# A change to a kernel

A Trainium2 kernel in raw Bass. Each change is traced through the code before it is run; then its result is given, and at the end why.

## The inputs

From the reference program:

~~~python
kernel_name = 'mk_adj_preln_d2_adj_r2_3a23d5'
_drawn_inputs = setup_inputs
def setup_inputs(seed: int=0):
    np.random.seed(seed)
    _w = jnp.asarray
    def _rec_inputs():
        import jax
        import jax.numpy as jnp
        _gk = jax.random.key(seed)
        x = -0.000929 + 1 * jax.random.normal(jax.random.fold_in(_gk, 1), (4096, 128), jnp.float32)
        _a = jax.random.bernoulli(jax.random.fold_in(_gk, 2), 0.00390625, (4096, 4096))
        _a = jnp.logical_or(_a, jnp.eye(4096, dtype=bool))
        _af = _a.astype(jnp.float32)
        adj = _af
        return (x, adj)
    x, adj = _rec_inputs()
    def _L0_gnn_setup():
        import jax, jax.numpy as jnp
        import numpy as np
        N, DIN, DOUT = (4096, 128, 128)
        NEG = -9000000000000000.0
        ALPHA = 0.2
        key = jax.random.key(seed)
        kx, ka, kw, ks, kr = jax.random.split(key, 5)
        X = jax.random.normal(kx, (N, DIN), dtype=jnp.float32)
        A = (jax.random.uniform(ka, (N, N)) < 0.01).astype(jnp.float32)
        A = A.at[jnp.arange(N), jnp.arange(N)].set(1.0)
        lim_w = float(np.sqrt(6.0 / (DIN + DOUT)))
        W = jax.random.uniform(kw, (DOUT, DIN), jnp.float32, -lim_w, lim_w)
        b = jnp.zeros((DOUT,), jnp.float32)
        lim_a = float(np.sqrt(6.0 / (DOUT + 1)))
        a_s = jax.random.uniform(ks, (DOUT, 1), jnp.float32, -lim_a, lim_a)
        a_r = jax.random.uniform(kr, (DOUT, 1), jnp.float32, -lim_a, lim_a)
        return {'X': X, 'A': A, 'W': W, 'b': b, 'a_s': a_s, 'a_r': a_r}
    _L0_gnn_all = _L0_gnn_setup()
    _L0_gnn_in = {k: v for k, v in _L0_gnn_all.items() if k in ('W', 'b', 'a_s', 'a_r')}
    del _L0_gnn_all
    def _L1_gnn_setup():
        import jax, jax.numpy as jnp
        import numpy as np
        N, D = (4096, 128)
        EDGE_PROB = 0.005
        COS_EPS = 1e-08
        key = jax.random.key(seed)
        kx, ka = jax.random.split(key)
        x = jax.random.normal(kx, (N, D), dtype=jnp.float32)
        adj = (jax.random.uniform(ka, (N, N)) < EDGE_PROB).astype(jnp.float32)
        return {'t': jnp.float32(0.0), 'x': x, 'adj': adj, 'alpha': jnp.float32(0.5), 'beta': jnp.float32(1.0)}
    _L1_gnn_all = _L1_gnn_setup()
    _L1_gnn_in = {k: v for k, v in _L1_gnn_all.items() if k in ('t', 'alpha', 'beta')}
    del _L1_gnn_all
    return {'x': x, 'adj': adj, 'L0_gnn_W': _L0_gnn_in['W'], 'L0_gnn_b': _L0_gnn_in['b'], 'L0_gnn_a_s': _L0_gnn_in['a_s'], 'L0_gnn_a_r': _L0_gnn_in['a_r'], 'L1_gnn_t': _L1_gnn_in['t'], 'L1_gnn_alpha': _L1_gnn_in['alpha'], 'L1_gnn_beta': _L1_gnn_in['beta']}
def setup_inputs(seed=0):
    import zlib
    import numpy as np
    out = dict(_drawn_inputs(seed))
    spreads = {'L0_gnn_b': (0.0, 0.1)}
    factors = {}
    for name, (base, spread) in spreads.items():
        noise = np.random.default_rng([zlib.crc32(name.encode()), seed]).standard_normal(out[name].shape)
        drawn = base * np.exp(spread * noise) if base else spread * noise
        out[name] = jnp.asarray(drawn.astype(out[name].dtype))
    for name, factor in factors.items():
        out[name] = (out[name] * factor).astype(out[name].dtype)
    return out
~~~

## The kernel

This version passes the check below. Parts that the changes do not touch are left out, as marked.

~~~python
from contextlib import ExitStack
import concourse.bass as bass
from concourse import mybir
ALU = mybir.AluOpType
ACT = mybir.ActivationFunctionType
F32 = mybir.dt.float32
F16 = mybir.dt.float16
BF16 = mybir.dt.bfloat16
U8 = mybir.dt.uint8
U16 = mybir.dt.uint16
F8 = mybir.dt.float8e5
AX = mybir.AxisListType
P = 128
SLOPE = 0.2
# ... lines 15 to 18 left out
H_SCALE = 64.0
EDGE = 1.0
EDGE_F8 = 2.0 ** -16
Y_SCALE = 64.0
# ... lines 23 to 30 left out
def gat_then_cosine_diffusion(nc, x, adjT, WT, params, out):
    N, D = x.shape
    T = N // P
    CW = 1024
    C = N // CW
    R = CW // P
    HW = CW // 2
    RH = R // 2
    A = D + 1
    BK = 3
    NT = C * T
    LOADS = 6
# ... lines 43 to 48 left out
    BANKS = [(k, min(BK, R - BK * k)) for k in range((R + BK - 1) // BK)]
    def wait(engine, semaphore, value):
        if not (isinstance(value, int) and value <= 0):
            engine.wait_ge(semaphore, value)
    with ExitStack() as ctx:
        def sb(name, shape, dt=F32):
            return ctx.enter_context(nc.sbuf_tensor(name, shape, dt))
        def sem(name):
            return ctx.enter_context(nc.semaphore(name))
        adj8 = sb("adj8", [P, NT, CW], U8)
        stage = sb("stage", [P, 4, CW])
        cbuf = sb("cbuf", [P, T * A])
        gbuf = sb("gbuf", [P, T, 2 * A], F16)
        res = sb("res", [P, T, D])
        wt = sb("wt", [P, 2, CW])
        degs = sb("degs", [P, 2, HW], U16)
        degb = sb("degb", [P, CW], BF16)
        ident = sb("ident", [P, P])
        ones = sb("ones", [P, P])
# ... lines 68 to 73 left out
        rstd = sb("rstd", [P, T])
        dis = sb("dis", [P, T])
# ... lines 76 to 80 left out
        vj = sb("vj", [P, T])
        gj = sb("gj", [P, T])
        rden = sb("rden", [P, R])
        sc = sb("sc", [P, 16])
        (C_RMAX, C_RTOP, C_M8R, C_M2R, C_PBS, C_BAS, C_EMA, C_SIG, C_MSIG,
         C_BSC, C_NB, C_E0, C_AS, C_T, C_BND, C_TAU) = range(16)
        def col(k):
            return sc[:, k:k + 1]
# ... lines 89 to 94 left out
        SHIFT = 16
        cb = cbuf[:, SHIFT:SHIFT + N]
        h1 = cbuf[:, SHIFT:SHIFT + N].rearrange("p (t d) -> p t d", d=D)
        hp = cbuf[:, :].bitcast(F16)[:, 0:T * (2 * D + 1)].rearrange("p (t a) -> p t a", a=2 * D + 1)
        late = flat(adj8[:, NT - T:NT, :]).bitcast(F32)
        h0T = late[:, 0:T * D]
        h0 = late[:, T * D:2 * T * D].rearrange("p (t d) -> p t d", d=D)
        wt3 = stage[:, 3, :]
        wk = flat(adj8[:, NT - T - 4:NT - T, :]).bitcast(F32)
# ... lines 104 to 109 stand in the diff
        w_sb, as_sb, bc_sb = wk[:, 0:P], wk[:, P:2 * P], wk[:, 2 * P:3 * P]
        ar_as = wk[:, 3 * P:3 * P + 2]
        alpha, beta = wk[:, 3 * P + 2:3 * P + 3], wk[:, 3 * P + 3:3 * P + 4]
        brow = wk[:, 3 * P + 4:4 * P + 5]
        wtr = wk[:, 4 * P + 8:4 * P + 8 + A]
        ws_sb = wk[:, 6 * P:7 * P]
        adj_words = flat(adj8[:, :, :]).bitcast(I32).rearrange("p (n i) -> p n i", i=CW // 4)
# ... lines 117 to 119 left out
        fin = flat(stage[:, 2:4, :])[:, 0:R * A].rearrange("p (r a) -> p r a", a=A)
        hnT = flat(gbuf[:, :, :])[:, 0:2 * N].rearrange("p (k i) -> p k i", k=2)
        hn = flat(degs[:, :, :]).bitcast(F16).rearrange("p (k t d) -> p k t d", k=2, d=D)
        tot = degb[:, :].bitcast(F32)[:, 0:A]
        hparts = wt[:, 1, :].bitcast(F16).rearrange("p (k t d) -> p k t d", k=2, d=D)
        ps = ctx.enter_context(nc.psum_tensor("ps", [P, 8, 512], F32))
        def area(k):
            return flat(ps[:, 2 * k:2 * k + 2, :])
        def first_bank(c):
            return BK * (c % 2)
        def acc(fb, r, width):
            b, o = bank(r)
            return ps[:, fb + b, o:o + width]
        cbp = area(3)
        D_BANKS = ((0, 1), (2, 6))
        def deg_cols(fb):
            return ps[:, fb + 2, 260:260 + R]
        def accs(fb, k, n):
# ... lines 138 to 143 stand in the diff
        x_loaded = [sem(f"x_loaded{q}") for q in range(C)]
        w_loaded = sem("w_loaded")
        adj_loaded = [sem(f"adj_loaded{s}") for s in range(LOADS)]
        c_placed = sem("c_placed")
        consts_ready = sem("consts_ready")
# ... lines 149 to 152 left out
        wprod_kept = sem("wprod_kept")
        abs_ready = sem("abs_ready")
        l1_psum = sem("l1_psum")
        g_scaled = sem("g_scaled")
        g_step = sem("g_step")
        nmr_ready = sem("nmr_ready")
        h0_ready = [sem(f"h0_ready{q}") for q in range(C)]
        h0T_psum = sem("h0T_psum")
# ... lines 161 to 166 stand in the diff
        rmax_one = sem("rmax_one")
        rmax_all = sem("rmax_all")
        shift_ready = sem("shift_ready")
        vg_ready = sem("vg_ready")
        first_c = sem("first_c")
        c_step = sem("c_step")
        scal_ready = sem("scal_ready")
        g_ready = sem("g_ready")
        c_ready = sem("c_ready")
# ... lines 176 to 206 left out
        at = adjT.rearrange("(t p) (c i) -> c t p i", p=P, i=CW)
        POW_LN0 = [q + 1 for q in range(C)]
        def POW_DIS(c):
            return C + 2 * c + 1
        def POW_LN1(c):
            return C + 2 * c + 2
        POW_NORM = (3 * C + 1, 3 * C + 2)
# ... lines 214 to 220 stand in the diff
        block = ctx.enter_context(nc.Block())
        @block.sync
        def _(sp):
            sp.dma_start(par_sb, params).then_inc(w_loaded, 16)
            sp.dma_start(wtr[:, 0:D], WT).then_inc(w_loaded, 16)
            for q in range(C):
                sp.dma_start(res[:, q * R:(q + 1) * R, :], xt[:, q * R:(q + 1) * R, :]).then_inc(x_loaded[q], 16)
            for sub in range(2 * C):
                sp.wait_ge(hn_split, sub + 1)
                for k in range(2):
                    sp.dma_start_transpose(
                        hnT[:, k, sub * HW:(sub + 1) * HW].rearrange("p (t i) -> p t i", i=P),
                        hn[:, k, :, :].rearrange("p t d -> p (t d)")).then_inc(hnT_turned, 16)
            pieces = [(c * R, (c + 1) * R) for c in range(C - 1)] + [(T - R, T - RH), (T - RH, T)]
            for k, (t0, t1) in enumerate(pieces):
                sp.wait_ge(out_ready, k + 1)
                sp.dma_start(ot[:, t0:t1, :], res[:, t0:t1, :]).then_inc(stored, 16)
            sp.wait_ge(stored, 16 * len(pieces))
        @block.gpsimd
        def _(pool):
            pool.memset(ident[:, :], 0.0).then_inc(consts_ready, 1)
            pool.memset(half[:, :], -0.5).then_inc(consts_ready, 1)
            pool.memset(ones[:, :], 1.0).then_inc(consts_ready, 1)
# ... lines 244 to 247 left out
            pool.affine_select(out=ident[:, :], in_=ident[:, :], compare_op=ALU.not_equal, fill=1.0, base=0,
                               pattern=[[-1, P]], channel_multiplier=1).then_inc(consts_ready, 1)
            def power(answer, dst, src, w):
                pool.wait_ge(pow_asked, answer)
                nc.gpsimd.tensor_tensor(dst[:, w], pow_in[:, src, w], half[:, w], ALU.pow).then_inc(pow_done, 1)
            def load(m):
                if m >= LOADS:
                    pool.wait_ge(adj_loaded[m % LOADS], 16 * (m // LOADS))
                c, t = m // TP, 2 * (m % TP)
# ... lines 257 to 269 stand in the diff
                pool.wait_ge(g_step, 2 * part + 1)
                nc.gpsimd.tensor_copy(high, product).then_inc(g_step, 1)
                pool.wait_ge(g_step, 2 * part + 2)
                nc.gpsimd.tensor_tensor(gbuf[:, t0:t1, A:A + D], product, high, ALU.subtract).then_inc(g_ready, 1)
            def count_edges(c, k):
                m = c * TP + k
                wait_loaded(pool, m)
                if k == 1:
                    wait(pool, degb_ready, c)
# ... lines 279 to 282 left out
                nc.gpsimd.tensor_tensor(degw, before, adj_words[:, 2 * m:2 * m + 2, :], ALU.add).then_inc(count_step, 1)
            for c in range(C):
                for k in range(TP):
                    m = c * TP + k
                    if m + LOADS < NT // 2:
                        if m + LOADS == (NT - T - 25) // 2:
                            pool.wait_ge(s_psum, C)
# ... lines 290 to 298 stand in the diff
                        power(POW_DIS(c - 1), dis, 1, chunk_cols[c - 1])
                    if c >= 1 and k == 5:
                        power(POW_LN1(c - 1), rstd, 0, chunk_cols[c - 1])
            power(POW_DIS(C - 1), dis, 1, chunk_cols[C - 1])
            power(POW_LN1(C - 1), rstd, 0, chunk_cols[C - 1])
            power(POW_NORM[0], invn, 2, slice(0, T - R))
            power(POW_NORM[1], invn, 2, chunk_cols[C - 1])
        @block.scalar
        def _(act):
            def normalize(dst, t):
                return nc.scalar.activation(dst, res[:, t, :], ACT.Relu, bias=nmr[:, t:t + 1], scale=rstd[:, t:t + 1])
            act.wait_ge(w_loaded, 16 * 2)
            nc.scalar.activation(abs_w, wtr[:, 0:D], ACT.Abs).then_inc(abs_ready, 1)
            act.wait_ge(wprod_ready, 1)
            nc.scalar.activation(wtr[:, D:A], ps[:, 7, 128:129], ACT.Copy).then_inc(wprod_kept, 1)
            nc.scalar.activation(brow[:, D:A], ps[:, 7, 130:131], ACT.Copy).then_inc(wprod_kept, 1)
            nc.scalar.activation(col(C_BAS), ps[:, 7, 131:132], ACT.Copy).then_inc(wprod_kept, 1)
            nc.scalar.activation(ws_sb, ps[:, 7, 0:P], ACT.Copy).then_inc(wprod_kept, 1)
            nc.scalar.activation(col(C_EMA), alpha, ACT.Exp, scale=-1.0).then_inc(scal_ready, 1)
            def norm0(q):
                act.wait_ge(nmr_ready, q + 1)
                for t in range(q * R, (q + 1) * R):
# ... lines 321 to 338 stand in the diff
                nc.scalar.activation(c_full(q), c_full(q), ACT.Exp, scale=-1.0).then_inc(c_step, 1)
                act.wait_ge(c_step, 3 * q - 1)
# ... lines 341 to 357 stand in the diff
            for f, w in enumerate(halves_of):
# ... lines 359 to 367 stand in the diff
                    ins = normalize(h1[:, c * R + r, :], c * R + r)
                if R - 1 in rows:
                    ins.then_inc(h1_ready, 1)
            def dis_h(q, rows=range(R)):
                act.wait_ge(pow_done, POW_DIS(q))
                for r in rows:
                    t = q * R + r
                    ins = nc.scalar.activation(dh[:, t, 0, :], h1[:, t, :], ACT.Copy, scale=dis[:, t:t + 1])
                if R - 1 in rows:
                    ins.then_inc(dh_hi, 1)
            def squares(q):
# ... lines 379 to 381 left out
                squared = flat(ps[:, 1:3, :]) if q < C - 1 else area(2)
                for t in range(R):
                    ins = nc.scalar.activation(squared[:, t * D:(t + 1) * D], h1[:, q * R + t, :], ACT.Square,
                                               accum_out=ssq[:, q * R + t:q * R + t + 1])
                ins.then_inc(ssq_ready, 1)
            for c in range(C - 1):
                place_c(c + 1)
# ... lines 389 to 395 stand in the diff
                squares(q)
            def make_hn(c, hf):
                wait(act, hnT_turned, 32 * (2 * c + hf))
                for t in range(RH):
                    tile = c * R + hf * RH + t
                    ins = nc.scalar.activation(hn[:, 0, t, :], row(h1, tile), ACT.Copy, scale=invn[:, tile:tile + 1])
                ins.then_inc(hn_ready, 1)
            def high_hp(c):
                wait(act, hp_ready, c)
                nc.scalar.activation(hparts[:, 0, :, :], h1[:, bass.ds(c * R, R), :], ACT.Copy,
                                     scale=H_SCALE).then_inc(hp_hi, 1)
# ... lines 407 to 424 left out
            def expo(n, par):
                act.wait_ge(z_ready, n + 1)
                nc.scalar.activation(area(par), area(par), ACT.Exp, bias=col(C_NB),
                                     scale=col(C_BSC)).then_inc(q_ready, 1)
            def y_high(n, par):
                act.wait_ge(y_ready, n + 1)
                wait(act, y_used, n - 1)
                nc.scalar.activation(yp[:, par, 0, :], wt[:, par, :], ACT.Copy,
                                     scale=Y_SCALE).then_inc(yhi_ready, 1)
# ... lines 434 to 438 left out
            def keep_sums(c):
                wait(act, out_ready, c)
                for k, n in BANKS:
                    if k < len(BANKS) - 1:
                        act.wait_ge(sums_ready, c * (len(BANKS) - 1) + k + 1)
                    else:
                        act.wait_ge(y_used, (c + 1) * T)
                    nc.scalar.activation(fin[:, k * BK:k * BK + n, :], accs(4, k, n), ACT.Copy).then_inc(sums_kept, 1)
# ... lines 447 to 462 left out
        def _(pe):
            pe.wait_ge(w_loaded, 16 * 2)
            pe.matmul(ps[:, 7, 0:P], w_sb, as_sb, start=True, stop=True)
            pe.matmul(ps[:, 7, 128:129], w_sb, ar_as[:, 0:1], start=True, stop=True)
            pe.matmul(ps[:, 7, 130:132], bc_sb, ar_as, start=True, stop=True).then_inc(wprod_ready, 1)
            pe.wait_ge(consts_ready, 7)
            pe.wait_ge(abs_ready, 1)
            pe.matmul(ps[:, 6, 0:D], ones[:, :], abs_w, start=True, stop=True).then_inc(l1_psum, 1)
            def keep_clock(n, b):
                for _ in range(n):
# ... lines 473 to 519 stand in the diff
                    n = c * T + t
                    pe.wait_ge(p_ready, 2 * k0 + n + 1)
                    low, high = (halves(weights(n))[:, k, :] for k in range(HALVES))
                    G = row(gbuf, 2 * k0 + t)
                    for r in range(R):
                        w = slice(r * P, (r + 1) * P)
                        pe.matmul(acc(fb, r, A), high[:, w], G[:, 0:A],
                                  start=t == 0 and isinstance(k0, int) and r % BK == 0, stop=False,
                                  skip_group_check=True)
                        pe.matmul(acc(fb, r, A), high[:, w], G[:, A:2 * A], start=False, stop=False,
                                  skip_group_check=True)
                        mm = pe.matmul(acc(fb, r, A), low[:, w], G[:, 0:A], start=False, stop=False,
                                       skip_group_check=True)
                    mm.then_inc(p_used, 1)
# ... lines 534 to 536 left out
            def degrees(c):
                pe.wait_ge(degb_ready, c + 1)
                for r in range(R):
                    mm = pe.matmul(deg_cols(first_bank(c))[:, r:r + 1], degb[:, r * P:(r + 1) * P], onesb[:, 0:1],
                                   start=r == 0, stop=r == R - 1, skip_group_check=True)
                mm.then_inc(deg_psum, 1)
# ... lines 543 to 549 stand in the diff
                        attend(0, k)
                    for q in range(2, C):
                        pe.wait_ge(g_ready, q + 1)
                        attend_three(0, 4 + 3 * (q - 2))
                        pe.wait_ge(c_step, 3 * q - 5)
                        scores(q)
                    pe.wait_ge(g_ready, len(G_PARTS))
# ... lines 557 to 573 left out
            def diffuse(c, hf, t):
                if t % R == 0:
                    pe.wait_ge(dh_lo, t // R + 1)
                edges = adj8[:, c * T + t, hf * HW:(hf + 1) * HW].bitcast(F8)
                for r in range(RH):
                    mm = pe.matmul(ps[:, D_BANKS[hf][r // 2], (r % 2) * 2 * D:(r % 2 + 1) * 2 * D],
                                   edges[:, r * P:(r + 1) * P], dh[:, t, :, :].rearrange("p k d -> p (k d)"),
                                   start=t == 0 and r % 2 == 0, stop=t == T - 1, skip_group_check=True)
                if t == T - 1:
                    mm.then_inc(d_psum[hf], 1)
# ... lines 584 to 595 left out
            def cosine(c, t, n, par):
                wait(pe, y_ready, n - 1)
                if isinstance(n, int) and n < 2:
                    pe.wait_ge(d_free[par], C)
                for a, b in ((0, 0), (0, 1), (1, 0)):
                    for f in range(CW // 512):
                        mm = pe.matmul(ps[:, 2 * par + f, :], hnT[:, a, bass.ds(t * P, P)],
                                       hnT[:, b, bass.ds(c * CW + f * 512, 512)],
                                       start=(a, b) == (0, 0), stop=a == 1, skip_group_check=True)
                mm.then_inc(z_ready, 1)
            def weigh(t, n, par, c=None):
                first, last = c is not None and t == 0, c is not None and t == T - 1
                pe.wait_ge(ylo_ready, n + 1)
                for r in range(R):
                    if first and r % BK == 0:
                        wait(pe, sums_kept, ((c - 1) * len(BANKS) + r // BK + 1) if c >= 1 else 0)
                    hi, lo = (yp[:, par, k, r * P:(r + 1) * P] for k in range(2))
                    pe.matmul(acc(4, r, A), hi, hp[:, t, 0:A], start=first and r % BK == 0, stop=False,
                              skip_group_check=True)
                    pe.matmul(acc(4, r, D), hi, hp[:, t, A:A + D], start=False, stop=False, skip_group_check=True)
                    mm = pe.matmul(acc(4, r, A), lo, hp[:, t, 0:A], start=False, stop=False, skip_group_check=True)
                    if last and r % BK == BK - 1:
                        mm.then_inc(sums_ready, 1)
                mm.then_inc(y_used, 1)
            def sum_h1(tiles):
                for t in tiles:
                    pe.matmul(ps[:, 7, 0:A], ones16[:, :], hp[:, t, 0:A], start=(t == 0), stop=False,
                              skip_group_check=True)
                    mm = pe.matmul(ps[:, 7, 0:D], ones16[:, :], hp[:, t, A:A + D], start=False, stop=(t == T - 1),
                                   skip_group_check=True)
                if T - 1 in tiles:
                    mm.then_inc(tot_psum, 1)
# ... lines 628 to 635 left out
            for c in range(C):
# ... lines 637 to 644 left out
                for t in range(T - 4, T):
# ... lines 646 to 648 left out
                    elif c + 1 < C:
# ... lines 650 to 652 left out
        def _(dve):
            class Chain:
                def __init__(self, semaphore, base=0):
                    self.semaphore, self.base, self.k = semaphore, base, 0
                def link(self, ins):
                    self.k += 1
                    ins.then_inc(self.semaphore, 1)
                    dve.wait_ge(self.semaphore, self.base + self.k)
            pro = Chain(dve_step)
            def row_stats(c, rows):
                for t in rows:
                    ins = nc.vector.bn_stats(bst[:, t, :], res[:, c * R + t, :])
                pro.link(ins)
            def ask_rstd(c, m=0):
                for t in range(R):
                    ins = nc.vector.bn_aggr(mv[:, m, t, :], bst[:, t, :])
                pro.link(ins)
                nc.vector.tensor_scalar(pow_in[:, 0, c * R:(c + 1) * R], mv[:, m, :, 1], LN_EPS, None,
                                        ALU.add).then_inc(pow_asked, 1)
# ... lines 672 to 674 left out
            def mean_shift(c, answer, m=0):
                dve.wait_ge(pow_done, answer)
                w = slice(c * R, (c + 1) * R)
                nc.vector.scalar_tensor_tensor(out=nmr[:, w], in0=mv[:, m, :, 0], scalar=-1.0, in1=rstd[:, w],
                                               op0=ALU.mult, op1=ALU.mult).then_inc(nmr_ready, 1)
            def center(q, m):
                w = slice(q * R, (q + 1) * R)
                pro.link(nc.vector.tensor_tensor(h0[:, w, :], res[:, w, :],
                                                 mv[:, m, :, 0:1].broadcast_to([P, R, D]), ALU.subtract))
            def norm0(q):
                dve.wait_ge(pow_done, POW_LN0[q])
                w = slice(q * R, (q + 1) * R)
                nc.vector.scalar_tensor_tensor(
                    out=h0[:, w, :], in0=h0[:, w, :], scalar=0.0, in1=rstd[:, w].unsqueeze(2).broadcast_to([P, R, D]),
# ... lines 689 to 699 stand in the diff
            dve.wait_ge(l1_psum, 1)
            pro.link(nc.vector.scalar_tensor_tensor(out=bound, in0=ps[:, 6, 0:D], scalar=H_MAX, in1=abs_b,
                                                    op0=ALU.mult, op1=ALU.add))
            pro.link(nc.vector.tensor_reduce(col(C_BND), bound, AX.X, ALU.max))
            pro.link(nc.vector.tensor_scalar(col(C_BND), col(C_BND), TINY, None, ALU.max))
            nc.vector.reciprocal(col(C_TAU), col(C_BND))
            dve.wait_ge(x_loaded[0], 16)
            statistics(0, 0)
            dve.wait_ge(x_loaded[1], 16)
            statistics(1, 1)
            mean_shift(0, POW_LN0[0], 0)
            dve.wait_ge(x_loaded[2], 16)
            statistics(2, 0)
            mean_shift(1, POW_LN0[1], 1)
            dve.wait_ge(x_loaded[3], 16)
            statistics(3, 1)
            center(2, 0)
            norm0(2)
# ... lines 718 to 724 stand in the diff
            nc.vector.tensor_scalar(col(C_MSIG), col(C_SIG), -1.0, -1.0, ALU.mult, ALU.add)
# ... lines 726 to 754 stand in the diff
                pro.link(nc.vector.scalar_tensor_tensor(out=gbuf[:, :, A + D], in0=gj[:, :], scalar=G_SCALE,
                                                        in1=gbuf[:, :, D], op0=ALU.mult, op1=ALU.subtract))
                nc.vector.tensor_scalar(gj[:, :], gj[:, :], col(C_TAU), G_SCALE, ALU.mult,
                                        ALU.mult).then_inc(g_scaled, 1)
            def pack_v():
                dve.wait_ge(vg_ready, 1)
                pro.link(nc.vector.tensor_scalar(halves(disd[:, :])[:, 1, :], vj[:, :], P_SCALE * BELOW, None, ALU.mult))
                pro.link(nc.vector.scalar_tensor_tensor(out=halves(disd[:, :])[:, 0, :], in0=vj[:, :], scalar=P_SCALE,
                                                        in1=halves(disd[:, :])[:, 1, :], op0=ALU.mult,
                                                        op1=ALU.subtract))
            def first_low_c():
                for f in range(2):
                    w = slice(f * HW, (f + 1) * HW)
                    dve.wait_ge(first_c, f + 5)
# ... lines 769 to 775 stand in the diff
                nc.vector.scalar_tensor_tensor(out=words[:, 0, :], in0=c_full(q), scalar=P_SCALE, in1=words[:, 1, :],
                                               op0=ALU.mult, op1=ALU.subtract).then_inc(c_ready, 1)
            def edge_weights(c, t):
                n = c * T + t
                wait_loaded(dve, n // 2)
                wait(dve, p_used, n + 1 - BUFFERS)
                nc.vector.scalar_tensor_tensor(out=weights(n), in0=cbp,
                                               scalar=disd[:, t:t + 1], in1=adj8[:, n, :],
                                               op0=ALU.max, op1=ALU.mult).then_inc(p_ready, 1)
            def sum_counts(c):
                dve.wait_ge(count_step, (c + 1) * (TP - 1))
                wait(dve, deg_psum, c)
                even, odd = (degs[:, k, :].bitcast(U8) for k in range(2))
                nc.vector.tensor_tensor(degb[:, :], even, odd, ALU.add).then_inc(degb_ready, 1)
# ... lines 790 to 795 left out
            def ask_dis(c):
                dve.wait_ge(deg_psum, c + 1)
                nc.vector.tensor_scalar(pow_in[:, 1, c * R:(c + 1) * R], deg_cols(first_bank(c)), EDGE,
                                        1.0 / (EDGE * DH_SCALE ** 2), ALU.max, ALU.mult).then_inc(pow_asked, 1)
            def invert_den(c):
                dve.wait_ge(p_used, (c + 1) * T)
                dve.wait_ge(deg_psum, c + 1)
                for k, n in BANKS:
                    ins = nc.vector.reciprocal(rden[:, k * BK:k * BK + n], accs(first_bank(c), k, n)[:, :, D])
                pro.link(ins)
                pro.link(nc.vector.tensor_scalar(rden[:, :], rden[:, :], col(C_BND), None, ALU.mult))
            def add_attention(c, rows):
                fb = first_bank(c)
                for r in rows:
                    dst = res[:, c * R + r, :]
                    ins = nc.vector.scalar_tensor_tensor(out=dst, in0=acc(fb, r, D), scalar=rden[:, r:r + 1], in1=dst,
                                                         op0=ALU.mult, op1=ALU.add)
                if R - 1 in rows:
                    ins.then_inc(acc_free, 1)
            def dis_h_low(q, rows=range(R)):
                dve.wait_ge(dh_hi, q + 1)
                for t in rows:
                    t += q * R
                    ins = nc.vector.scalar_tensor_tensor(out=dh[:, t, 1, :], in0=h1[:, t, :], scalar=dis[:, t:t + 1],
                                                         in1=dh[:, t, 0, :], op0=ALU.mult, op1=ALU.subtract)
                if R - 1 in rows:
                    ins.then_inc(dh_lo, 1)
            low, high = range(R // 2), range(R // 2, R)
# ... lines 824 to 831 stand in the diff
            low_c(1)
            edge_pairs(0, 10, 13)
            low_c(2)
# ... lines 835 to 841 stand in the diff
                invert_den(c - 1)
                add_attention(c - 1, low)
                edge_pair(c, 3)
                add_attention(c - 1, high)
                ask_dis(c - 1)
# ... lines 847 to 863 left out
            def take_diffusion(chain, c, hf, part):
                dve.wait_ge(d_psum[hf], c + 1)
                for r in range(RH):
                    tile = c * R + hf * RH + r
                    o = (r % 2) * 2 * D + part * D
                    ins = nc.vector.scalar_tensor_tensor(
                        out=row(res, tile), in0=ps[:, D_BANKS[hf][r // 2], o:o + D], scalar=disd[:, bass.ds(tile, 1)],
                        in1=row(res, tile), op0=ALU.mult, op1=ALU.add)
                if part:
                    chain.link(ins)
                else:
                    ins.then_inc(d_free[hf], 1)
            def split_hn(c, hf):
                dve.wait_ge(hn_ready, 2 * c + hf + 1)
                for t in range(RH):
                    tile = c * R + hf * RH + t
                    ins = nc.vector.scalar_tensor_tensor(out=hn[:, 1, t, :], in0=row(h1, tile),
                                                         scalar=invn[:, bass.ds(tile, 1)], in1=hn[:, 0, t, :],
                                                         op0=ALU.mult, op1=ALU.subtract)
                ins.then_inc(hn_split, 1)
            def drop_h1(chain, c):
                w = bass.ds(c * R, R)
                chain.link(nc.vector.scalar_tensor_tensor(out=res[:, w, :], in0=h1[:, w, :], scalar=col(C_MSIG),
                                                          in1=res[:, w, :], op0=ALU.mult, op1=ALU.add))
# ... lines 888 to 892 left out
            def place_hp(c):
# ... lines 894 to 896 left out
                nc.vector.tensor_copy(hp[:, w, A:A + D], hparts[:, 1, :, :]).then_inc(hp_ready, 1)
# ... lines 898 to 906 left out
            def ask_norms(which, w):
                dve.wait_ge(ssq_ready, C - 1 + which)
                nc.vector.tensor_scalar(pow_in[:, 2, w], ssq[:, w], COS_EPS ** 2, 1.0 / HN_SCALE ** 2,
                                        ALU.max, ALU.mult).then_inc(pow_asked, 1)
# ... lines 911 to 938 left out
            def mask(n, par):
                dve.wait_ge(q_ready, n + 1)
                wait(dve, ylo_ready, n - 1)
                nc.vector.scalar_tensor_tensor(out=wt[:, par, :], in0=area(par), scalar=col(C_E0),
                                               in1=adj8[:, n, :], op0=ALU.subtract, op1=ALU.mult).then_inc(y_ready, 1)
            def y_low(n, par):
                dve.wait_ge(yhi_ready, n + 1)
                nc.vector.scalar_tensor_tensor(out=yp[:, par, 1, :], in0=wt[:, par, :], scalar=Y_SCALE,
                                               in1=yp[:, par, 0, :], op0=ALU.mult,
                                               op1=ALU.subtract).then_inc(ylo_ready, 1)
            def take_sums(c):
                dve.wait_ge(out_ready, c)
                for k, n in BANKS:
                    if k < len(BANKS) - 1:
                        dve.wait_ge(sums_ready, c * (len(BANKS) - 1) + k + 1)
                    else:
                        dve.wait_ge(y_used, (c + 1) * T)
                    ins = nc.vector.tensor_tensor(fin[:, k * BK:k * BK + n, :], accs(4, k, n),
                                                  tot[:, :].unsqueeze(1).broadcast_to([P, n, A]), ALU.add)
                pro.link(ins)
            def add_tot(c, rows):
                dve.wait_ge(sums_kept, (c + 1) * len(BANKS))
# ... lines 961 to 966 left out
            def finish(c, rows):
                for r in rows:
                    dst = res[:, c * R + r, :]
                    ins = nc.vector.scalar_tensor_tensor(out=dst, in0=fin[:, r, 0:D], scalar=rden[:, r:r + 1],
                                                         in1=dst, op0=ALU.mult, op1=ALU.add)
                if R - 1 in rows or c == C - 1:
                    ins.then_inc(out_ready, 1)
# ... lines 974 to 1034 left out
~~~

## The check

Each version is built for the chip and then run in the instruction-level simulator with its race detector on. The run must end, and the outputs must be finite and agree with the reference within bounds. A version can fail by a data race, a semaphore race, a deadlock, NaN or inf, wrong values, a read of memory that it has not written, or a refusal by the build. The simulator fills memory that was never written with NaN and refuses most reads of bytes that still belong to an earlier tile.

## Change 1, to the kernel above

~~~diff
--- before.py
+++ after.py
@@ -104,6 +104,7 @@
         wk2 = flat(adj8[:, NT - T - 8:NT - T - 4, :]).bitcast(F32)
         abs_w, bound, abs_b = (wk2[:, k * P:(k + 1) * P] for k in range(3))
         H32 = flat(adj8[:, NT - T - 25:NT - T - 8, :]).bitcast(F32)[:, 0:T * A].rearrange("p (t a) -> p t a", a=A)
+        ranks = dis
         def c_full(q):
             return stage[:, q % (C - 1), :]
         par_sb = wk[:, 0:4 * P + 4]
@@ -138,6 +139,7 @@
             return ps[:, fb + k, 0:n * A].rearrange("p (r a) -> p r a", a=A)
         BUFFERS = 3
         EARLY = 4
+        FINISH = (6, 10, 14)
         def weights(n):
             b = n % BUFFERS
             return wt3 if b == 2 else wt[:, b, :]
@@ -161,6 +163,9 @@
         h0T_ready = sem("h0T_ready")
         H_psum = sem("H_psum")
         H_kept = sem("H_kept")
+        H_kept_act = sem("H_kept_act")
+        r_psum = sem("r_psum")
+        G_split = sem("G_split")
         s_psum = sem("s_psum")
         rmax_part = sem("rmax_part")
         rmax_row = sem("rmax_row")
@@ -214,7 +219,9 @@
         FIRST_GROUPS = [(hf, 2 * q + g) for q in range(T // (2 * GROUP)) for hf in range(2) for g in range(2)]
         def last(c):
             return isinstance(c, int) and c == C - 1
-        H_BANK = (4, 4, 0, 4)
+        H_AREA = (0, 1, 2, 2)
+        TURNS = (0, 2, 1, 3)
+        R_COL = 420
         G_PARTS = [(0, 2), (2, R)] + [(q * R, (q + 1) * R) for q in range(1, C)]
         def wait_loaded(engine, m):
             engine.wait_ge(adj_loaded[m % LOADS], 16 * (m // LOADS + 1))
@@ -257,13 +264,18 @@
                 pool.dma_start(adj8[:, 2 * m:2 * m + 2, :],
                                at[c, t:t + 2].rearrange("t p i -> p t i")).then_inc(adj_loaded[m % LOADS], 16)
             chunk_cols = [slice(q * R, (q + 1) * R) for q in range(C)]
-            power(POW_LN0[0], rstd, 0, chunk_cols[0])
-            pool.wait_ge(x_loaded[C - 1], 16)
-            for m in range(LOADS):
-                load(m)
-            for q in range(1, C):
+            for q in range(C):
                 power(POW_LN0[q], rstd, 0, chunk_cols[q])
-            def make_G(part, t0, t1):
+                if q >= 1:
+                    load(2 * q - 2)
+                    load(2 * q - 1)
+            def finish_G(part):
+                t0, t1 = G_PARTS[part]
+                pool.wait_ge(G_split, part - 1)
+                nc.gpsimd.tensor_tensor(gbuf[:, t0:t1, A:A + D], H32[:, t0:t1, 0:D], gbuf[:, t0:t1, 0:D],
+                                        ALU.subtract).then_inc(g_ready, 1)
+            def make_G(part):
+                t0, t1 = G_PARTS[part]
                 product, high = H32[:, t0:t1, 0:D], gbuf[:, t0:t1, 0:D]
                 nc.gpsimd.tensor_tensor(product, product, gj[:, t0:t1].unsqueeze(2).broadcast_to([P, t1 - t0, D]),
                                         ALU.mult).then_inc(g_step, 1)
@@ -290,9 +302,11 @@
                         load(m + LOADS)
                     if m == EARLY:
                         pool.wait_ge(g_scaled, 1)
-                        pool.wait_ge(H_kept, C)
-                        for part, (t0, t1) in enumerate(G_PARTS):
-                            make_G(part, t0, t1)
+                        pool.wait_ge(H_kept, 1)
+                        make_G(0)
+                        make_G(1)
+                    if m in FINISH:
+                        finish_G(2 + FINISH.index(m))
                     if k >= 1:
                         count_edges(c, k)
                     if c >= 1 and k == 3:
@@ -321,18 +335,29 @@
                     ins = normalize(h0[:, t, :], t)
                 ins.then_inc(h0_ready[q], 1)
             def keep_h0T(q):
-                act.wait_ge(h0T_psum, q + 1)
-                nc.scalar.activation(h0T[:, q * CW:(q + 1) * CW], area(q % 2), ACT.Copy).then_inc(h0T_ready, 1)
+                k = TURNS.index(q)
+                act.wait_ge(h0T_psum, k + 1)
+                nc.scalar.activation(h0T[:, q * CW:(q + 1) * CW], area(k % 2), ACT.Copy).then_inc(h0T_ready, 1)
             norm0(0)
             keep_h0T(0)
             norm0(1)
-            for q in range(1, C):
+            for q in TURNS[1:]:
                 keep_h0T(q)
-            act.wait_ge(shift_ready, 1)
+            def keep_H_act(q):
+                act.wait_ge(H_psum, q + 1)
+                nc.scalar.activation(H32[:, q * R:(q + 1) * R, 0:D],
+                                     area(H_AREA[q]).rearrange("p (t d) -> p t d", d=D), ACT.Copy).then_inc(H_kept_act, 1)
+            def split_G(part):
+                t0, t1 = G_PARTS[part]
+                for t in range(t0, t1):
+                    ins = nc.scalar.activation(gbuf[:, t, 0:D], H32[:, t, 0:D], ACT.Copy, scale=gj[:, t:t + 1])
+                for t in range(t0, t1):
+                    ins = nc.scalar.activation(H32[:, t, 0:D], H32[:, t, 0:D], ACT.Copy, scale=gj[:, t:t + 1])
+                ins.then_inc(G_split, 1)
             def c_exp(q):
                 act.wait_ge(s_psum, q + 1)
                 if q == C - 1:
-                    act.wait_ge(c_ready, 1)
+                    act.wait_ge(c_ready, 2)
                 nc.scalar.activation(c_full(q), area(2), ACT.Relu, bias=col(C_PBS),
                                      scale=1 - SLOPE).then_inc(c_step, 1)
                 act.wait_ge(c_step, 3 * q - 2)
@@ -341,17 +366,19 @@
                 nc.scalar.activation(halves(cb[:, q * CW:(q + 1) * CW])[:, 1, :], c_full(q), ACT.Copy,
                                      scale=P_SCALE * BELOW).then_inc(c_step, 1)
             def place_c(q):
-                act.wait_ge(c_ready, q + 1)
+                act.wait_ge(c_ready, q + 2)
                 wait(act, p_ready, q * T)
                 nc.scalar.activation(cbp, cb[:, q * CW:(q + 1) * CW], ACT.Copy).then_inc(c_placed, 1)
             halves_of = [slice(f * HW, (f + 1) * HW) for f in range(2)]
             act.wait_ge(s_psum, 1)
+            act.wait_ge(shift_ready, 1)
             for w in halves_of:
-                nc.scalar.activation(c_full(0)[:, w], area(0)[:, w], ACT.Relu, bias=col(C_PBS),
+                nc.scalar.activation(c_full(0)[:, w], area(2)[:, w], ACT.Relu, bias=col(C_PBS),
                                      scale=1 - SLOPE).then_inc(first_c, 1)
-            nc.scalar.activation(vj[:, :], H32[:, :, D], ACT.Exp, bias=col(C_M8R),
+            act.wait_ge(shift_ready, 2)
+            nc.scalar.activation(vj[:, :], ranks[:, :], ACT.Exp, bias=col(C_M8R),
                                  scale=1 - SLOPE).then_inc(vg_ready, 1)
-            nc.scalar.activation(gj[:, :], H32[:, :, D], ACT.Exp, bias=col(C_M2R), scale=SLOPE).then_inc(vg_ready, 1)
+            nc.scalar.activation(gj[:, :], ranks[:, :], ACT.Exp, bias=col(C_M2R), scale=SLOPE).then_inc(vg_ready, 1)
             for f, w in enumerate(halves_of):
                 act.wait_ge(first_c, f + 1)
                 nc.scalar.activation(c_full(0)[:, w], c_full(0)[:, w], ACT.Exp, scale=-1.0).then_inc(first_c, 1)
@@ -359,9 +386,20 @@
                 act.wait_ge(first_c, f + 3)
                 nc.scalar.activation(halves(cb[:, w])[:, 1, :], c_full(0)[:, w], ACT.Copy,
                                      scale=P_SCALE * BELOW).then_inc(first_c, 1)
+            for f, w in enumerate(halves_of):
+                act.wait_ge(c_ready, f + 1)
+                nc.scalar.activation(cbp[:, w], cb[:, w], ACT.Copy).then_inc(c_placed, 1)
             nc.scalar.activation(col(C_E0), col(C_NB), ACT.Exp).then_inc(scal_ready, 1)
+            keep_H_act(2)
+            act.wait_ge(g_scaled, 1)
+            act.wait_ge(H_kept, 2)
+            split_G(2)
+            keep_H_act(3)
             for q in range(1, C):
                 c_exp(q)
+                if q < C - 1:
+                    act.wait_ge(H_kept_act, q + 1)
+                    split_G(q + 2)
             def norm1(c, rows=range(R)):
                 act.wait_ge(nmr_ready, 3 + c)
                 for r in rows:
@@ -389,7 +427,7 @@
                 norm1(c)
                 act.wait_ge(h1_ready, c + 1)
                 if c == 0:
-                    act.wait_ge(c_ready, C)
+                    act.wait_ge(c_ready, C + 1)
                 dis_h(c)
             act.wait_ge(acc_free, C - 1)
             for q in range(C - 1):
@@ -473,47 +511,63 @@
                     pe.matmul(ps[:, b, 0:P], ones16[:, :], ones16[:, :], start=True, stop=True)
             def turn_h0(q):
                 pe.wait_ge(h0_ready[q], 1)
-                if q >= 2:
-                    pe.wait_ge(h0T_ready, q - 1)
+                k = TURNS.index(q)
+                wait(pe, h0T_ready, k - 1)
                 for t in range(R):
-                    mm = pe.transpose(area(q % 2)[:, t * P:(t + 1) * P], h0[:, q * R + t, :], ident[:, :])
+                    mm = pe.transpose(area(k % 2)[:, t * P:(t + 1) * P], h0[:, q * R + t, :], ident[:, :])
                 mm.then_inc(h0T_psum, 1)
             def project(q):
-                pe.wait_ge(h0T_ready, q + 1)
                 if q == 0:
-                    pe.wait_ge(wprod_kept, 4)
+                    pe.wait_ge(h0T_ready, 3)
+                if q == 1:
+                    pe.wait_ge(h0T_ready, C)
                 if q == 2:
-                    pe.wait_ge(h0T_ready, C)
-                elif q >= 1:
-                    pe.wait_ge(H_kept, (q + 1) // 2)
-                for t in range(R):
-                    mm = pe.matmul(acc(H_BANK[q], t, A), h0T[:, (q * R + t) * P:(q * R + t + 1) * P], wtr,
+                    pe.wait_ge(first_c, 2)
+                if q == 3:
+                    pe.wait_ge(H_kept_act, 1)
+                for f in range(2):
+                    for t in range(f * RH, (f + 1) * RH):
+                        pe.matmul(area(H_AREA[q])[:, t * D:(t + 1) * D],
+                                  h0T[:, (q * R + t) * P:(q * R + t + 1) * P], wtr[:, 0:D],
+                                  start=t == f * RH, stop=False, skip_group_check=True)
+                    mm = pe.matmul(area(H_AREA[q])[:, f * HW:(f + 1) * HW], ones[0:1, :],
+                                   brow[0:1, 0:D].unsqueeze(1).broadcast_to([1, RH, D]),
+                                   start=False, stop=True, skip_group_check=True)
+                mm.then_inc(H_psum, 1)
+            def rank(q):
+                pe.wait_ge(h0T_ready, TURNS.index(q) + 1)
+                for t in range(q * R, (q + 1) * R):
+                    mm = pe.matmul(ps[:, 7, R_COL + t:R_COL + t + 1], h0T[:, t * P:(t + 1) * P], wtr[:, D:A],
                                    start=True, stop=True)
-                mm.then_inc(H_psum, 1)
+                mm.then_inc(r_psum, 1)
             def scores(q, parts=range(CW // 512)):
                 for f in parts:
-                    mm = pe.matmul(ps[:, (0 if q == 0 else 4) + f, :], ws_sb,
+                    mm = pe.matmul(ps[:, 4 + f, :], ws_sb,
                                    h0T[:, q * CW + f * 512:q * CW + (f + 1) * 512], start=True, stop=True)
                 if CW // 512 - 1 in parts:
                     mm.then_inc(s_psum, 1)
             keep_clock(110, 3)
             turn_h0(0)
+            keep_clock(14, 3)
+            pe.wait_ge(wprod_kept, 4)
+            rank(0)
+            scores(0)
+            keep_clock(8, 3)
+            turn_h0(2)
+            turn_h0(1)
+            rank(2)
+            turn_h0(3)
+            rank(1)
             project(0)
-            turn_h0(1)
-            turn_h0(2)
-            project(1)
-            turn_h0(3)
-            project(2)
-            project(3)
-            pe.wait_ge(H_kept, 3)
-            scores(0, (0,))
+            rank(3)
             pe.wait_ge(rmax_part, 1)
             pe.transpose(ps[0:1, 7, 256:256 + P], col(C_RMAX), ident[:, :]).then_inc(rmax_row, 1)
-            scores(0, (1,))
             pe.wait_ge(rmax_one, 1)
             pe.matmul(ps[:, 7, 400:401], ones[0:1, :], sc[0:1, C_RTOP:C_RTOP + 1],
                       start=True, stop=True).then_inc(rmax_all, 1)
-            keep_clock(150, 2)
+            project(1)
+            project(2)
+            keep_clock(70, 1)
             def attend(c, k, k0=0):
                 fb = first_bank(c)
                 for t in (2 * k, 2 * k + 1):
@@ -543,7 +597,10 @@
             for c in range(C):
                 if c == 0:
                     pe.wait_ge(g_ready, 1)
+                    pe.wait_ge(H_kept, 2)
                     attend(0, 0)
+                    project(3)
+                    pe.wait_ge(H_kept_act, 2)
                     scores(1)
                     pe.wait_ge(g_ready, 2)
                     for k in range(1, 4):
@@ -689,11 +746,8 @@
                     op0=ALU.max, op1=ALU.mult).then_inc(h0_ready[q], 1)
             def keep_H(q):
                 dve.wait_ge(H_psum, q + 1)
-                for k, n in BANKS:
-                    t0 = q * R + k * BK
-                    ins = nc.vector.tensor_tensor(H32[:, t0:t0 + n, :], accs(H_BANK[q], k, n),
-                                                  brow.unsqueeze(1).broadcast_to([P, n, A]), ALU.add)
-                ins.then_inc(H_kept, 1)
+                nc.vector.tensor_copy(H32[:, q * R:(q + 1) * R, 0:D],
+                                      area(H_AREA[q]).rearrange("p (t d) -> p t d", d=D)).then_inc(H_kept, 1)
             dve.wait_ge(w_loaded, 16 * 2)
             pro.link(nc.vector.scalar_tensor_tensor(out=abs_b, in0=brow[:, 0:D], scalar=-1.0, in1=brow[:, 0:D],
                                                     op0=ALU.mult, op1=ALU.max))
@@ -718,7 +772,6 @@
             center(3, 1)
             norm0(3)
             dve.wait_ge(wprod_kept, 4)
-            keep_H(0)
             dve.wait_ge(scal_ready, 1)
             pro.link(nc.vector.tensor_scalar(col(C_T), col(C_EMA), 1.0, None, ALU.add))
             pro.link(nc.vector.reciprocal(col(C_SIG), col(C_T)))
@@ -726,29 +779,19 @@
             nc.vector.tensor_scalar(col(C_BSC), beta, 1.0 / HN_SCALE ** 2, None, ALU.mult)
             nc.vector.scalar_tensor_tensor(out=col(C_NB), in0=beta, scalar=-1.0, in1=beta, op0=ALU.mult, op1=ALU.min)
             pro.link(nc.vector.tensor_scalar(col(C_AS), col(C_BAS), 1 - SLOPE, None, ALU.mult))
-            for q in range(1, C - 1):
-                keep_H(q)
-            dve.wait_ge(H_psum, C)
-            for k, n in BANKS:
-                t0 = (C - 1) * R + k * BK
-                ins = nc.vector.tensor_tensor(H32[:, t0:t0 + n, D], accs(H_BANK[-1], k, n)[:, :, D],
-                                              brow[:, D:A].broadcast_to([P, n]), ALU.add)
-            pro.link(ins)
-            nc.vector.tensor_reduce(col(C_RMAX), H32[:, :, D], AX.X, ALU.max).then_inc(rmax_part, 1)
-            def keep_last(k, n):
-                t0 = (C - 1) * R + k * BK
-                return nc.vector.tensor_tensor(H32[:, t0:t0 + n, 0:D], accs(H_BANK[-1], k, n)[:, :, 0:D],
-                                               brow[:, 0:D].unsqueeze(1).broadcast_to([P, n, D]), ALU.add)
-            keep_last(*BANKS[0])
+            keep_H(0)
+            dve.wait_ge(r_psum, C)
+            pro.link(nc.vector.tensor_scalar(ranks[:, :], ps[:, 7, R_COL:R_COL + T], brow[:, D:A], None, ALU.add))
+            nc.vector.tensor_reduce(col(C_RMAX), ranks[:, :], AX.X, ALU.max).then_inc(rmax_part, 1)
             dve.wait_ge(rmax_row, 1)
             nc.vector.tensor_reduce(sc[0:1, C_RTOP:C_RTOP + 1], ps[0:1, 7, 256:256 + P], AX.X,
                                     ALU.max).then_inc(rmax_one, 1)
-            keep_last(*BANKS[1])
             dve.wait_ge(rmax_all, 1)
-            nc.vector.tensor_scalar(col(C_M2R), ps[:, 7, 400:401], -SLOPE, None, ALU.mult)
-            pro.link(nc.vector.tensor_scalar(col(C_M8R), ps[:, 7, 400:401], -(1 - SLOPE), None, ALU.mult))
-            nc.vector.tensor_tensor(col(C_PBS), col(C_AS), col(C_M8R), ALU.subtract).then_inc(shift_ready, 1)
-            keep_last(*BANKS[2]).then_inc(H_kept, 1)
+            nc.vector.scalar_tensor_tensor(out=col(C_PBS), in0=ps[:, 7, 400:401], scalar=1 - SLOPE, in1=col(C_AS),
+                                           op0=ALU.mult, op1=ALU.add).then_inc(shift_ready, 1)
+            nc.vector.tensor_scalar(col(C_M8R), ps[:, 7, 400:401], -(1 - SLOPE), None, ALU.mult)
+            nc.vector.tensor_scalar(col(C_M2R), ps[:, 7, 400:401], -SLOPE, None, ALU.mult).then_inc(shift_ready, 1)
+            keep_H(1)
             def weigh_ones():
                 dve.wait_ge(vg_ready, 2)
                 pro.link(nc.vector.tensor_scalar(gbuf[:, :, D], gj[:, :], G_SCALE, None, ALU.mult))
@@ -769,7 +812,7 @@
                     words = halves(cb[:, w])
                     ins = nc.vector.scalar_tensor_tensor(out=words[:, 0, :], in0=c_full(0)[:, w], scalar=P_SCALE,
                                                          in1=words[:, 1, :], op0=ALU.mult, op1=ALU.subtract)
-                ins.then_inc(c_ready, 1)
+                    ins.then_inc(c_ready, 1)
             def low_c(q):
                 dve.wait_ge(c_step, 3 * q)
                 words = halves(cb[:, q * CW:(q + 1) * CW])
@@ -824,8 +867,7 @@
             pack_v()
             weigh_ones()
             first_low_c()
-            dve.wait_ge(c_ready, 1)
-            pro.link(nc.vector.tensor_copy(cbp, cb[:, 0:CW]))
+            dve.wait_ge(c_placed, 2)
             for k in range(4):
                 edge_pair(0, k)
             edge_pairs(0, 4, 10)
@@ -835,7 +877,7 @@
             edge_pairs(0, 13)
             for c in range(1, C):
                 sum_counts(c - 1)
-                dve.wait_ge(c_placed, c)
+                dve.wait_ge(c_placed, c + 2)
                 edge_pair(c, 0)
                 edge_pair(c, 1)
                 edge_pair(c, 2)
~~~

### Trace

1. Hunks in order, with N=4096, T=32, C=4, R=8, A=129, RH=4:
   - `ranks = dis` gives the `dis` tile a second name.
   - `FINISH = (6, 10, 14)` is added.
   - Semaphores `H_kept_act`, `r_psum` and `G_split` are added.
   - `H_AREA = (0, 1, 2, 2)` replaces `H_BANK`. `TURNS = (0, 2, 1, 3)` and `R_COL = 420` are new.
   - Pool: the loads are interleaved with the powers, and `finish_G` is split out of `make_G`.
   - Pool: at `m == EARLY` only parts 0 and 1 are made.
   - ACT: `keep_h0T` follows `TURNS`; `keep_H_act` and `split_G` are new; `c_ready` counts move by one; `cbp` is placed in halves.
   - ACT: the loop over `c_exp` gains waits and `split_G` calls.
   - PE: `turn_h0`, `project`, `rank`, `scores` and the prologue order change. `project(3)` moves after `attend(0, 0)`.
   - DVE: `keep_H` becomes a copy, ranks come from bank 7, and the shift arithmetic is reordered.
   - DVE: `first_low_c` increments twice, and `c_placed` waits become 2 and `c + 2`.

2. Transposes and areas. `TURNS.index` gives 0→0, 2→1, 1→2, 3→3. PE turns chunk 0 into area 0 (banks 0, 1), 2 into area 1 (banks 2, 3), 1 into area 0 and 3 into area 1. The waits `wait(pe, h0T_ready, k - 1)` are none, none, 1 and 2. ACT keeps them in the same order, so each area is read before it is rewritten. `rank` waits for 1, 2, 3 and 4 in call order 0, 2, 1, 3, which matches that keeping order.

3. Projection banks.
   - `project(0)` writes banks 0, 1 after `h0T_ready` 3, by which time chunk 1 has left area 0.
   - `project(1)` writes banks 2, 3 after `h0T_ready` reaches 4.
   - `project(2)` writes banks 4, 5 after `first_c` 2, when ACT has read both halves of `scores(0)`.
   - Does `keep_clock(70, 1)` overwrite `project(0)` in bank 1? It follows `first_c` 2, which follows `shift_ready` 1, set by a DVE instruction after `keep_H(0)`. The Trainium skill (TensorE page) says VectorE's queue is strict FIFO, and several links wait between the two instructions, so the read is over.
   - `attend(0, 0)` uses banks 0 to 2 after `H_kept` 2. `project(3)` rewrites banks 4, 5 after `H_kept_act` 1.

4. Accumulation flags. In `project`, each bank opens with `start=t == f * RH`, and the other tiles fall on disjoint columns. The Trainium skill (PSUM page) says a first matmul clears the whole bank's bits. The tiles therefore overwrite, and the `brow` matmul then adds over all 512 columns. Its operands have K=1 on partition 0, with 128 output rows and 512 columns, which fit one bank.

5. Ranks. The columns 420 to 451 of bank 7 are written after `wprod_kept` 4, so ACT's reads of that bank are finished. DVE reads after `r_psum` 4. PE next touches bank 7 after `rmax_part`, then after `rmax_one`. `ranks` is written before `shift_ready`, which ACT awaits before the two `Exp` reads. Pool writes `dis` only after `pow_asked` from `ask_dis`, which DVE issues after `vg_ready`. The alias closes.

6. `cbp` (banks 6, 7). ACT places half f after `c_ready` f+1, and it has already waited for `shift_ready` 2, the last DVE read of column 400. DVE waits for `c_placed` 2, and chunk c waits for c+2: two halves plus `place_c(1..c)`. `place_c(q)` waits for `c_ready` q+2, two from chunk 0 plus one per later chunk. These counts agree.

7. Pool. Loads 0 to 5 go to slots 0 to 11, clear of the aliases from slot 71 upward. `make_G(0)` and `make_G(1)` cover tiles 0 to 7, which `keep_H(0)` (`H_kept` 1) provides. `finish_G` waits for `G_split` 1, 2 and 3 at m = 6, 10 and 14, for parts 2, 3 and 4. So three `split_G` calls on ACT must complete.

8. ACT's calls by hand. First `keep_H_act(2)`, which needs `H_psum` 3 and raises `H_kept_act` to 1. Next come `g_scaled` 1, `H_kept` 2, and `split_G(2)` on tiles 8 to 15. `keep_H_act(3)` then needs `H_psum` 4 from `project(3)`, which follows `attend(0, 0)`. That needs `g_ready` 1 and the DVE weights, both reachable, since `c_placed` 2 is issued earlier on ACT. `H_kept_act` becomes 2.

9. Does the in-place second loop of `split_G` race with the first loop's reads? Both run on ACT, whose queue the Trainium skill (TensorE page) calls strict FIFO, and eight (or R) instructions separate each read from its write. No cross-engine access lies between, because Pool waits for `G_split`. This is a weak suspicion, not a finding.

10. The loop `for q in range(1, C)` next.
    - q=1: `c_exp(1)` needs `s_psum` 2. PE waits for `H_kept_act` 2, then runs `scores(1)`. ACT's `act.wait_ge(H_kept_act, q + 1)` asks for 2, which is met; `split_G(3)` runs and `G_split` becomes 2.
    - q=2: `c_exp(2)` needs `s_psum` 3. PE reaches it after `g_ready` 3, which is `finish_G(2)`, and `c_step` 1. Then the same line asks for `H_kept_act` 3.
    - q=3 is excluded by `if q < C - 1`.

11. Can `H_kept_act` reach 3? Its name is new in this diff. The only increment is the `.then_inc(H_kept_act, 1)` on the single activation inside `keep_H_act`. It is called twice, for 2 and for 3. The maximum is 2, and no later call follows on ACT. The wait for 3 can never be met.

12. Consequences. ACT stops before `split_G(4)`, so `G_split` stays at 2. Pool at m = 14 stands on `pool.wait_ge(G_split, 3)`. `g_ready` stays at 4, and PE stops by `pe.wait_ge(g_ready, len(G_PARTS))`, which asks for 5. PE's `scores(3)` may issue, but ACT never reaches `c_exp(3)`. Later chunks and the output stores never run.

13. One remaining place: overwriting `H32` from load m = 35 follows `s_psum` 4 and Pool's count chain, some of whose waits are left out. Pool never gets that far here.

14. Forecast: the decisive fault is the count in `act.wait_ge(H_kept_act, q + 1)`, which asks for 3 of a semaphore that tops out at 2. It holds on every schedule. The accesses ahead of it closed, leaving only the weak suspicion about `split_G`'s in-place writes. The version should hang.

Verdict before the run: it deadlocks (chance of passing: 2 in 100).

### Result

The version deadlocked.

~~~text
DeadlockException: Deadlock detected!
simulate(): machine quiescent with 19 timeline(s) still parked — deadlock:
  core 0 I-1787: parked on SemWait { wait: SyncWait { sync_type: semaphore, id: 144, ant_name: Some("g_ready"), wait_mode: sem_ge_imm, wait_value: Some(5), wait_reg: None }, receive_overhead_ns: 12 }
  core 0 I-204: parked on SemWait { wait: SyncWait { sync_type: semaphore, id: 133, ant_name: Some("G_split"), wait_mode: sem_ge_imm, wait_value: Some(3), wait_reg: None }, receive_overhead_ns: 35 }
  core 0 I-561: parked on SemWait { wait: SyncWait { sync_type: semaphore, id: 131, ant_name: Some("H_kept_act"), wait_mode: sem_ge_imm, wait_value: Some(3), wait_reg: None }, receive_overhead_ns: 8 }
[cut]
~~~

## Trying a fix

Step 11 found it: ACT's I-561 asks `H_kept_act` for 3, but two calls of `keep_H_act` give 2; Pool's `G_split` 3 and PE's `g_ready` 5 follow. Part q+2 is chunk q+1, kept by call q, so the wait must ask for q.

~~~diff
--- before.py
+++ after.py
@@ -399,5 +399,5 @@
                 c_exp(q)
                 if q < C - 1:
-                    act.wait_ge(H_kept_act, q + 1)
+                    act.wait_ge(H_kept_act, q)
                     split_G(q + 2)
             def norm1(c, rows=range(R)):
~~~

`split_G(3)` reads chunk 2, covered by count 1, and `split_G(4)` reads chunk 3, covered by count 2. The second increment is ordered after the first through `project(3)`, so the lower count adds no semaphore race. `G_split` then reaches 3 and `g_ready` 5. The remaining risk is a fault in the later phases that the deadlock hid, such as reuse of the `H32` slots; the printed waits seem to order that reuse, so a pass is likely. Chance of passing: 89 in 100.

The patched version passed the check.

The pass confirms that both waits of the loop can now be met, at 1 and 2, and that the chains behind them run to the stores; the patched version was not run on a chip. The patch cures the fault and gives up no printed part of the change. Each wait still covers the chunk that the next `split_G` reads. PE's own waits on the same semaphore ask for 1 and 2, so no other printed place needs mending.

## Why change 1 failed

The rule, from the code, is that a semaphore wait above the total of all increments never ends. Before the change the largest wait equalled the total: Pool asked `H_kept` for `C`, and DVE raised it once for each of the four chunks. A chip could not meet this wait either (not run).

The trace in hindsight. The forecast was right, and by the right cause. Steps 10 and 11 decided it, and step 12's chain matches the other two waits that the message prints.

Step 3 miscounts on the way: it lets "several links" wait between `keep_H(0)` and `shift_ready`, where the code has one `pro.link`, and the other waits are for `r_psum`, `rmax_row` and `rmax_all`. Its conclusion is unaffected. In step 9, seven instructions, not eight, lie between each read and its write; nothing rests on that count.

The in-place suspicion of step 9 also stands in the patched version, which raised no race in the simulator; that says nothing about the chip. Step 13 left the `H32` overwrite open because the count chain there is partly left out. The passing run reported nothing against it.

To carry over. When a change adds a semaphore or alters its increments or waits, total the increments and compare that total with the largest value that any wait asks for, checking which item each increment stands for.
